# A change to a kernel

A Trainium2 kernel in raw Bass. Each change is traced through the code before it is run; then its result is given, and at the end why.

## The inputs

The reference program's inputs, by name, type and shape:

~~~text
x: float32 [2, 512, 512]
ctx_2048: float32 [2, 1024, 512]
mask_BxS2_bk0: bool [2, 1024]
L0_attn_wq: float32 [512, 2048]
L0_attn_wk: float32 [512, 512]
L0_attn_wv: float32 [512, 128]
L0_attn_wo: float32 [512, 512]
L0_ffn_Wg: float32 [2, 512, 8]
L0_ffn_bg: float32 [2, 8]
L0_ffn_Wup: float32 [6, 512, 256]
L0_ffn_bup: float32 [6, 256]
L0_ffn_Wsw: float32 [6, 256, 256]
L0_ffn_bsw: float32 [6, 256]
L0_ffn_Wdn: float32 [6, 256, 512]
L0_ffn_bdn: float32 [6, 512]
L0_ffn_Wsu: float32 [512, 512]
L0_ffn_bsu: float32 [512]
L0_ffn_Wsa: float32 [256, 256]
L0_ffn_bsa: float32 [256]
L0_ffn_Wsd: float32 [512, 512]
L0_ffn_bsd: float32 [512]
L1_attn_W_Q: float32 [16, 512, 128]
L1_attn_W_K: float32 [16, 512, 128]
L1_attn_W_V: float32 [16, 512, 128]
L1_attn_W_O: float32 [16, 128, 512]
L1_attn_b_Q: float32 [16, 128]
L1_attn_b_K: float32 [16, 128]
L1_attn_b_V: float32 [16, 128]
L1_attn_b_O: float32 [512]
L1_ffn_W1: float32 [7, 512, 512]
L1_ffn_Wg: float32 [7, 512, 512]
L1_ffn_W2: float32 [7, 512, 512]
L1_ffn_Ws1: float32 [512, 512]
L1_ffn_Wsg: float32 [512, 512]
L1_ffn_Ws2: float32 [512, 512]
L1_ffn_gate_w: float32 [512, 7]
L1_ffn_gate_b: float32 [7]
L1_ffn_biases: float32 [7]
~~~

## The kernel

This version passes the check below. Parts that the changes do not touch are left out, as marked.

~~~python
from contextlib import ExitStack
import numpy as np
import concourse.bass as bass
from concourse import mybir
ALU = mybir.AluOpType
ACT = mybir.ActivationFunctionType
AX = mybir.AxisListType
F32 = mybir.dt.float32
F16 = mybir.dt.float16
F32R = mybir.dt.float32r
BF16 = mybir.dt.bfloat16
U8 = mybir.dt.uint8
I32 = mybir.dt.int32
P = 128
B, S, D = 2, 512, 512
# ... lines 16 to 19 left out
CT = S2 // P
H = 16
DQK = 128
KVH = 4
REP = H // KVH
DV = D // H
# ... lines 26 to 30 left out
XS = 2.0 ** 5
WS = 2.0 ** 8
PS_ = 2.0 ** 10
# ... lines 34 to 76 left out
class Norm:
    LATE = 3
    def __init__(self, c, ctx, ready, banks, to=None, norm=True, X=None, store=False):
        self.c, self.ready, self.banks, self.norm, self.to_dram = c, ready, banks, norm, store
        self.X = c.X if X is None else X
        self.XTh, self.XTl, self.scale = to or (c.XTh, c.XTl, XS)
# ... lines 83 to 108 left out
    def normalize(self, dve, t):
# ... lines 110 to 113 left out
        nc.vector.tensor_scalar(self.X[:, t, :], self.X[:, t, :], self.mv[:, t, 0:1], self.rstd[:, t:t + 1],
                                ALU.subtract, ALU.mult).then_inc(self.normed, 1)
    def bank(self, t):
        return self.c.PS[:, self.banks[t % len(self.banks)], :]
    def turn(self, pe, t):
        if self.norm:
            pe.wait_ge(self.normed, t + 1)
        else:
            pe.wait_ge(*self.ready(t))
        need(pe, self.xt_lo, t + 1 - len(self.banks))
        for k in range(KD):
            cols = slice(k * P, (k + 1) * P)
            last = pe.transpose(self.bank(t)[:, cols], self.X[:, t, cols], self.c.ident[:])
        last.then_inc(self.turned, 1)
    def high(self, act, t):
        act.wait_ge(self.turned, t + 1)
        self.c.nc.scalar.activation(self.XTh[:, :, t * P:(t + 1) * P], self.bank(t).rearrange("p (k q) -> p k q", k=KD),
                                    ACT.Copy, scale=self.scale).then_inc(self.xt_hi, 1)
    def low(self, dve, t):
        part = (slice(None), slice(None), slice(t * P, (t + 1) * P))
        dve.wait_ge(self.xt_hi, t + 1)
        self.c.nc.vector.scalar_tensor_tensor(out=self.XTl[part], in0=self.bank(t).rearrange("p (k q) -> p k q", k=KD),
                                              scalar=self.scale, in1=plain(self.XTh[part]), op0=ALU.mult,
                                              op1=ALU.subtract).then_inc(self.xt_lo, 1)
# ... lines 138 to 149 left out
    def pe_step(self, pe, t):
        if not self.to_dram and 2 <= t < NT + 2:
            self.turn(pe, t - 2)
# ... lines 153 to 189 left out
class Gate:
    BANK = 5
    def __init__(self, c, ctx, W, wg, bias, n, top, selection_bias=None, xt=None):
        self.c, self.W, self.wg, self.bias, self.n, self.top, self.selection_bias = c, W, wg, bias, n, top, selection_bias
        self.XTh, self.XTl, self.xs = xt or (c.XTh, c.XTl, XS)
# ... lines 195 to 240 left out
    def copy(self, act):
        for b in range(B):
            act.wait_ge(self.products_done, b + 1)
            self.c.nc.scalar.activation(self.gT[:, b, :], self.c.PS[0:self.n, 6 + b, :], ACT.Copy,
                                        scale=1.0 / (self.xs * self.wsc)).then_inc(self.copied, 1)
# ... lines 246 to 248 left out
    def split(self, dve):
# ... lines 250 to 253 left out
        nc.vector.scalar_tensor_tensor(out=self.wl[:], in0=self.w32[:], scalar=self.wsc, in1=plain(self.wh[:]),
                                       op0=ALU.mult, op1=ALU.subtract).then_inc(self.gate_parts, 1)
    def choose(self, dve):
# ... lines 257 to 270 left out
        nc.vector.tensor_tensor(E[:], G[:], over_e(m), ALU.subtract).then_inc(self.shifted, 1)
# ... lines 272 to 290 left out
        link(nc.vector.scalar_tensor_tensor(out=E[:], in0=rank[:], scalar=float(self.top), in1=E[:],
# ... lines 292 to 296 left out
def phase_ffn1(c, W, gate, **end):
    nc = c.nc
    with ExitStack() as ctx:
# ... lines 300 to 343 left out
        def split_lo(dve, e, q, ch):
            i, k = divmod(ch, KD)
            dve.wait_ge(w_hi, CH * e + ch + 1)
            nc.vector.scalar_tensor_tensor(out=wl[q][i][:, k, :], in0=st[i][:, k, :], scalar=WS,
                                           in1=wh[q][i][:, k, :], op0=ALU.mult, op1=ALU.subtract).then_inc(w_lo, 1)
# ... lines 349 to 386 left out
        def _(act):
            def g_part(e, m):
# ... lines 389 to 391 left out
                nc.scalar.activation(at(Gh, m), g32[:, m % 2, :], ACT.Copy).then_inc(g_hi, 1)
            def body(e):
                for m in range(UP):
# ... lines 395 to 397 left out
                    nc.scalar.activation(s32[:, m % 2, :], c.PS[:, 2 * (m % 2), :], ACT.Silu,
                                         scale=1.0 / (XS * WS)).then_inc(silu_done, 1)
# ... lines 400 to 410 left out
        def _(dve):
            def g_part(e, m):
                dve.wait_ge(g_hi, UP * e + m + 1)
                nc.vector.tensor_tensor(at(Gl, m), g32[:, m % 2, :], at(Gh, m), ALU.subtract).then_inc(g_lo, 1)
            def body(e, q, more):
                for m in range(UP):
# ... lines 417 to 422 left out
                    mine = range(CH * m // UP, CH * (m + 1) // UP) if more else ()
# ... lines 424 to 430 left out
                for t in range(NT):
# ... lines 432 to 436 left out
                    if not more:
# ... lines 438 to 446 left out
            nc.vector.tensor_scalar(ws[:], W[:], 1.0 / (XS * WS), None, ALU.mult).then_inc(ws_done, 1)
# ... lines 448 to 457 left out
def phase_ffn0(c, W, gate, src, res, dst, **end):
# ... lines 459 to 461 left out
    with ExitStack() as ctx:
# ... lines 463 to 535 left out
        def _(pool):
            def split_lo(e, q, ch):
                pool.wait_ge(w_hi, CH * e + ch + 1)
                nc.gpsimd.tensor_tensor(piece(wl[q], ch), piece(st, ch), plain(piece(wh[q], ch)),
                                        ALU.subtract).then_inc(w_lo, 1)
            def body(e, q, more):
                if more:
                    for ch in range(CH):
                        split_lo(e + 1, 1 - q, ch)
                for m in (0, 2):
                    pool.wait_ge(g_hi, UP * e + m + 1)
                    nc.gpsimd.tensor_tensor(at(Gl, m), g32[:, m, :], plain(at(Gh, m)), ALU.subtract).then_inc(g_lo, 1)
# ... lines 548 to 617 left out
        def _(act):
            def g_part(e, m):
# ... lines 620 to 622 left out
                nc.scalar.activation(at(Gh, m), g32[:, m, :], ACT.Copy).then_inc(g_hi, 1)
            def body(e):
# ... lines 625 to 635 left out
                if isinstance(e, int) and e == 0:
                    act.wait_ge(wt_turned, 1)
                    nc.scalar.activation(WT[:].rearrange("e t p -> e (t p)"),
                                         c.PS[0:NE, 4:6, :].rearrange("e a b -> e (a b)"), ACT.Copy).then_inc(wt_done, 1)
# ... lines 640 to 658 left out
        def _(dve):
            def g_part(e, m):
                dve.wait_ge(g_hi, UP * e + m + 1)
                nc.vector.tensor_tensor(at(Gl, m), g32[:, m, :], plain(at(Gh, m)), ALU.subtract).then_inc(g_lo_dve, 1)
            def body(e, q, more):
                first = isinstance(e, int) and e == 0
                if more and not first:
                    for ch in range(CH):
                        split_hi(dve, e + 1, 1 - q, ch)
                for m in range(UP):
                    dve.wait_ge(h_hi, UP * e + m + 1)
                    nc.vector.tensor_tensor(at(Hl, m), h32[:, m, :], plain(at(Hh, m)), ALU.subtract).then_inc(h_lo, 1)
                if more and first:
# ... lines 672 to 682 left out
                if first:
                    for t in range(NT):
                        dve.wait_ge(biases_done, t + 1)
                        nc.vector.scalar_tensor_tensor(out=dst[:, t, :], in0=src[:, t, :], scalar=float(res),
# ... lines 687 to 689 left out
                for t in range(NT):
# ... lines 691 to 695 left out
                    if not more:
# ... lines 697 to 707 left out
def phase_attn1(c, **end):
    nc = c.nc
    GH = 4
    NG = H // GH
    U = GH * B
    EARLY = NT - 2
    SC = 1.0 / float(np.sqrt(DQK)) / (XS * XS)
    with ExitStack() as ctx:
# ... lines 716 to 720 left out
        bq = sb("bq", [P, 3, H], F32)
# ... lines 722 to 742 left out
        v_done, v_hi, v_lo = sem("v_done"), sem("v_hi"), sem("v_lo")
# ... lines 744 to 774 left out
        def _(pool):
            def z_part(g, u, uu):
# ... lines 777 to 779 left out
                nc.gpsimd.tensor_tensor(Zl[:, hh, to], z32[:, uu % 2, :], Zh[:, hh, to], ALU.subtract).then_inc(z_lo, 1)
# ... lines 781 to 787 left out
        def _(pe):
# ... lines 789 to 812 left out
            def turn(u, half):
                for qt in (2 * half, 2 * half + 1):
                    pe.wait_ge(norm_done, QT * u + qt + 1)
                    need(pe, pt_lo, QT * u + qt - 1)
                    for kt in range(qt + 1):
                        last = pe.transpose(c.PS[:, 4 + qt % 2, kt * P:(kt + 1) * P], Pr[:, qt, kt * P:(kt + 1) * P],
                                            c.ident[:])
                    last.then_inc(t_done, 1)
# ... lines 821 to 850 left out
            def v_tile(g, t):
# ... lines 852 to 855 left out
                else:
                    pe.wait_ge(v_lo, NT * g + t - 3)
# ... lines 858 to 862 left out
            def body(g):
# ... lines 864 to 871 left out
                for uu in range(U - 1):
# ... lines 873 to 878 left out
                    if uu == 0:
                        pe.wait_ge(v_lo, NT * (g + 1))
                    turn(u, 0)
# ... lines 882 to 884 left out
                    turn(u, 1)
# ... lines 886 to 891 left out
                turn(u, 0)
                output(g, 0)
                turn(u, 1)
# ... lines 895 to 907 left out
        def _(act):
            def head_bias(i, g, hh):
                return bq[:, i, GH * g + hh:GH * g + hh + 1] if isinstance(g, int) else bq[:, i, bass.ds(GH * g + hh, 1)]
            def qk(g, u, uu, j):
# ... lines 912 to 916 left out
                nc.scalar.activation(q32[:, q, j, :], c.PS[:, j, :], ACT.Identity, bias=head_bias(j, g, hh),
                                     scale=1.0 / WS).then_inc(qk_act, 1)
                nc.scalar.activation(Qh[:, q, j, :], c.PS[:, j, :], ACT.Identity, bias=head_bias(j, g, hh),
                                     scale=1.0 / WS).then_inc(qk_act, 1)
            def z_out(g, u, uu):
# ... lines 922 to 927 left out
                nc.scalar.activation(z32[:, uu % 2, :], c.PS[:, 6 + uu % 2, :], ACT.Identity,
                                     bias=head_bias(2, g, hh), scale=1.0 / PS_).then_inc(z_act, 1)
                nc.scalar.activation(Zh[:, hh, b * S:(b + 1) * S], c.PS[:, 6 + uu % 2, :], ACT.Identity,
                                     bias=head_bias(2, g, hh), scale=1.0 / PS_).then_inc(z_act, 1)
            def v_part(g, t):
# ... lines 933 to 935 left out
                nc.scalar.activation(Vh[:, t, :], c.PS[:, 4 + t % 4, :], ACT.Copy, scale=1.0 / WS).then_inc(v_hi, 1)
            def exp(u, uu, qt):
# ... lines 938 to 941 left out
                nc.scalar.activation(Pr[:, qt, 0:w], c.PS[:, 2 + qt % 2, 0:w], ACT.Exp, bias=nbias[:, i:i + 1],
                                     scale=SC, accum_out=rsum[:, i:i + 1]).then_inc(exp_done, 1)
            def turned(u, uu, qt):
# ... lines 945 to 947 left out
                nc.scalar.activation(PTh[:, uu % 2, 0:qt + 1, qt * P:(qt + 1) * P],
                                     c.PS[:, 4 + qt % 2, 0:(qt + 1) * P].rearrange("p (k q) -> p k q", q=P),
                                     ACT.Copy, scale=PS_).then_inc(pt_hi, 1)
# ... lines 951 to 983 left out
        def _(dve):
            def qk_lo_part(u, uu, j):
                q = uu % 2
                dve.wait_ge(qk_act, 4 * u + 2 * j + 2)
                nc.vector.tensor_tensor(Ql[:, q, j, :], q32[:, q, j, :], Qh[:, q, j, :], ALU.subtract).then_inc(qk_lo, 1)
# ... lines 989 to 997 left out
            def weight_lo(g, i):
                dve.wait_ge(w_hi, 4 * g + i + 1)
                flat = lambda a: a[:].rearrange("p k n -> p (k n)")
                nc.vector.scalar_tensor_tensor(out=flat(wl[i]), in0=flat(st[i]), scalar=WS, in1=flat(wh[i]),
                                               op0=ALU.mult, op1=ALU.subtract).then_inc(w_lo, 1)
            def add_output(g, t):
                dve.wait_ge(o_done, NT * g + t + 1)
                need(dve, added, NT * (g - 1) + t + 1)
                nc.vector.scalar_tensor_tensor(out=c.X[:, t, :], in0=c.PS[:, t % 2, :], scalar=1.0 / (XS * WS),
# ... lines 1007 to 1017 left out
            def v_part(g, t):
                dve.wait_ge(v_hi, NT * g + t + 1)
                nc.vector.scalar_tensor_tensor(out=Vl[:, t, :], in0=c.PS[:, 4 + t % 4, :], scalar=1.0 / WS,
                                               in1=Vh[:, t, :], op0=ALU.mult, op1=ALU.subtract).then_inc(v_lo, 1)
# ... lines 1022 to 1028 left out
            def turned(u, uu, qt):
                dve.wait_ge(pt_hi, QT * u + qt + 1)
                part = (slice(None), uu % 2, slice(0, qt + 1), slice(qt * P, (qt + 1) * P))
                nc.vector.scalar_tensor_tensor(
                    out=PTl[part], in0=c.PS[:, 4 + qt % 2, 0:(qt + 1) * P].rearrange("p (k q) -> p k q", q=P),
                    scalar=PS_, in1=PTh[part], op0=ALU.mult, op1=ALU.subtract).then_inc(pt_lo, 1)
            def body(g, more):
# ... lines 1036 to 1043 left out
                for uu in range(U):
# ... lines 1045 to 1068 left out
                    if uu in (3, 4) and more:
                        (weight_hi if uu == 3 else weight_lo)(g + 1, 0)
                for t in range(1, NT):
                    add_output(g, t)
                    if not more:
# ... lines 1074 to 1081 left out
            nc.vector.tensor_scalar(bq[:], bq[:], XS, None, ALU.mult).then_inc(const_done, 1)
# ... lines 1083 to 1091 left out
def phase_attn0(c, **end):
    nc = c.nc
    U = REP * B
    TL = U + B
    SC = 1.0 / float(np.sqrt(DQK)) / (XS * XS)
    NS = 3
    TURNS = [(0, 1), (2,), (3,)]
    NTU = len(TURNS)
    def turn_columns(j):
        first = SO0[TURNS[j][0]]
        return first, first + sum(SP0[qt] for qt in TURNS[j])
    def tiles(uu):
        b, hh = divmod(uu, REP)
        first = b * (REP + 1)
        return [first, first + 1] if hh == 0 else [first + 1 + hh]
    def ahead(g, uu, d, more):
        if uu + d < U:
            return [(g, uu + d)]
        return [(g + 1, uu + d - U)] if more else []
    with ExitStack() as ctx:
        sb = lambda name, shape, dt: c.sb(ctx, name, shape, dt)
        sem = lambda name: c.sem(ctx, name)
        wq32 = sb("wq32", [P, KD, REP * DQK], F32)
        wk32 = sb("wk32", [P, KD, DQK], F32)
        wv32 = sb("wv32", [P, KD, KVH * DV], F32)
        wo32 = sb("wo32", [P, KD, D], F32)
        wh = sb("wh", [P, KVH, REP + 1, KD, DQK], F16)
        wl = sb("wl", [P, KVH, REP + 1, KD, DQK], F16)
        wvh, wvl = sb("wvh", [P, KD, KVH * DV], F16), sb("wvl", [P, KD, KVH * DV], F16)
# ... lines 1121 to 1124 left out
        Vh, Vl = sb("Vh", [P, NT, KVH * DV], F16), sb("Vl", [P, NT, KVH * DV], F16)
# ... lines 1126 to 1139 left out
        v_done, v_hi, v_lo = sem("v_done"), sem("v_hi"), sem("v_lo")
# ... lines 1141 to 1150 left out
        def block_of(w, g, hh, cols=slice(0, DQK)):
# ... lines 1152 to 1175 left out
        def _(pool):
            def rotate(g, uu):
                for tl in tiles(uu):
                    n = TL * g + tl
                    b, hh = divmod(tl, REP + 1)
# ... lines 1181 to 1186 left out
                    nc.gpsimd.tensor_tensor(lo, r32[:, q, :], hi, ALU.subtract).then_inc(r_lo, 1)
            def body(g, more):
                for uu in range(U):
                    for a in ahead(g, uu, 1, more):
# ... lines 1191 to 1197 left out
        def _(pe):
            def project(g, uu):
                for tl in tiles(uu):
                    n = TL * g + tl
                    b, hh = divmod(tl, REP + 1)
                    pe.wait_ge(w_lo, 2 * (REP + 1) * g + 2 * (hh + 1))
# ... lines 1204 to 1218 left out
            def scores(g, uu, qt):
                u = U * g + uu
                b, hh = divmod(uu, REP)
# ... lines 1222 to 1233 left out
            def turn(g, uu, j):
                u = U * g + uu
                pe.wait_ge(exp_done, QT * u + TURNS[j][-1] + 1)
                need(pe, pt_lo, NTU * u + j - 1)
                first, _ = turn_columns(j)
                for qt in TURNS[j]:
                    for i in range(len(KT0[qt])):
                        to = SO0[qt] - first + i * P
                        last = pe.transpose(c.PS[:, 4 + (NTU * uu + j) % 2, to:to + P], Pr[:, qt, i * P:(i + 1) * P],
                                            c.ident[:])
                last.then_inc(t_done, 1)
            def values(g, uu):
                u = U * g + uu
                b = uu // REP
# ... lines 1248 to 1250 left out
                for qt in range(QT):
                    for i, kt in enumerate(KT0[qt]):
                        part = slice(SO0[qt] + i * P, SO0[qt] + (i + 1) * P)
                        vh, vl = value_columns(g, b * QT + kt)
                        last = products(pe, c.PS[:, 6, qt * DV:(qt + 1) * DV],
# ... lines 1256 to 1258 left out
            def value_columns(g, t):
                if isinstance(g, int):
                    return Vh[:, t, g * DV:(g + 1) * DV], Vl[:, t, g * DV:(g + 1) * DV]
                return Vh[:, t, bass.ds(g * DV, DV)], Vl[:, t, bass.ds(g * DV, DV)]
            pe.wait_ge(wv_lo, 1)
            for t in range(NT):
                need(pe, v_lo, t - 3)
                for k in range(KD):
                    tok = slice(t * P, (t + 1) * P)
                    last = products(pe, c.PS[:, 4 + t % 4, 0:KVH * DV], (c.XTh[:, k, tok], c.XTl[:, k, tok]),
                                    (wvh[:, k, :], wvl[:, k, :]), start=(k == 0), stop=(k == KD - 1))
                last.then_inc(v_done, 1)
            def turn_z(t):
                pe.wait_ge(z_out, U * KVH - (REP if t < QT else 0))
# ... lines 1273 to 1276 left out
            def output(t):
                pe.wait_ge(zt_lo, t + 1)
                need(pe, added, t - 1)
                for k in range(KD):
                    tok = slice(t * P, (t + 1) * P)
                    last = products(pe, c.PS[:, t % 2, :], (ZTh[:, k, tok], ZTl[:, k, tok]), (woh[:, k, :], wol[:, k, :]),
                                    start=(k == 0), stop=(k == KD - 1))
                last.then_inc(o_done, 1)
            def body(g, more):
                for uu in range(U):
                    scores(g, uu, 0)
                    scores(g, uu, 1)
                    for a in ahead(g, uu, 1, more):
                        rotate(*a)
                    for a in ahead(g, uu, 2, more):
                        project(*a)
# ... lines 1293 to 1303 stand in the diff
            pe.wait_ge(v_lo, NT)
            rotate(0, 0)
            project(0, 1)
            body(0, True)
            with pe.Fori(1, KVH - 1) as g:
                body(g, True)
            body(KVH - 1, False)
            pe.wait_ge(pt_lo, NTU * U * KVH)
            turn_z(0)
            turn_z(1)
            values(KVH - 1, U - 1)
            pe.wait_ge(wo_lo, 1)
            for t in range(NT):
                output(t)
                if t + 2 < NT:
                    turn_z(t + 2)
# ... lines 1320 to 1324 left out
        def _(act):
            def a_parts(g, uu):
                for tl in tiles(uu):
# ... lines 1328 to 1330 left out
                    nc.scalar.activation(Ah[:, tl % 2, :], c.PS[:, tl % 2, :], ACT.Copy, scale=1.0 / WS).then_inc(a_hi, 1)
            def rotated(g, uu):
                for tl in tiles(uu):
                    n = TL * g + tl
                    b, hh = divmod(tl, REP + 1)
                    act.wait_ge(r_sum, n + 1)
                    need(act, s_done, QT * (U * g + uu - (REP if hh == 0 else 1)))
                    nc.scalar.activation(Kh[:, b, :] if hh == 0 else Qh[:, uu % 2, :], r32[:, tl % 2, :],
                                         ACT.Copy).then_inc(r_hi, 1)
            for t in range(NT):
                act.wait_ge(v_done, t + 1)
                nc.scalar.activation(Vh[:, t, :], c.PS[:, 4 + t % 4, 0:KVH * DV], ACT.Copy, scale=1.0 / WS).then_inc(v_hi, 1)
            def exp(u, uu, qt):
# ... lines 1344 to 1347 left out
                nc.scalar.activation(Pr[:, qt, 0:w], c.PS[:, 2 + qt % 2, 0:w], ACT.Exp, bias=nbias[:, i:i + 1],
                                     scale=SC, accum_out=rsum[:, i:i + 1]).then_inc(exp_done, 1)
            def turned(u, uu, j):
# ... lines 1351 to 1353 left out
                first, last = turn_columns(j)
                nc.scalar.activation(PTh[:, uu % 2, first:last], c.PS[:, 4 + (NTU * uu + j) % 2, 0:last - first],
                                     ACT.Copy, scale=PS_).then_inc(pt_hi, 1)
            def body(g, more):
                for uu in range(U):
# ... lines 1359 to 1361 left out
                    for a in ahead(g, uu, 1, more):
# ... lines 1363 to 1367 left out
                    for a in ahead(g, uu, 2, more):
# ... lines 1369 to 1377 left out
            for t in range(NT):
                act.wait_ge(zt_done, t + 1)
                nc.scalar.activation(ZTh[:, :, t * P:(t + 1) * P], c.PS[:, 4 + t % 2, :].rearrange("p (k q) -> p k q", k=KD),
                                     ACT.Copy, scale=XS).then_inc(zt_hi, 1)
# ... lines 1382 to 1386 left out
        def _(dve):
            def weights(g, hh):
                if hh < 2:
                    dve.wait_ge(wk_in if hh == 0 else wq_in, 16 * (g + 1))
                for o in range(2):
                    src = wk32[:, :, o::2] if hh == 0 else wq32[:, :, (hh - 1) * DQK + o:hh * DQK:2]
                    hi, lo = (block_of(w, g, hh, slice(o * 64, o * 64 + 64)) for w in (wh, wl))
                    nc.vector.tensor_scalar(hi, src, WS, None, ALU.mult).then_inc(w_hi, 1)
                    dve.wait_ge(w_hi, 2 * (REP + 1) * g + 2 * hh + o + 1)
                    nc.vector.scalar_tensor_tensor(out=lo, in0=src, scalar=WS, in1=hi,
                                                   op0=ALU.mult, op1=ALU.subtract).then_inc(w_lo, 1)
            def a_parts(g, uu):
                for tl in tiles(uu):
                    n = TL * g + tl
                    dve.wait_ge(a_hi, n + 1)
                    nc.vector.scalar_tensor_tensor(out=Al[:, tl % 2, :], in0=c.PS[:, tl % 2, :], scalar=1.0 / WS,
                                                   in1=Ah[:, tl % 2, :], op0=ALU.mult, op1=ALU.subtract).then_inc(a_lo, 1)
# ... lines 1404 to 1417 left out
            def outputs(g, uu):
                u = U * g + uu
                b, hh = divmod(uu, REP)
# ... lines 1421 to 1423 left out
                first = (REP * g + hh) * DV
                cols = slice(first, first + DV) if isinstance(g, int) else bass.ds(first, DV)
                nc.vector.scalar_tensor_tensor(
                    out=Z[:, b * QT:(b + 1) * QT, cols], in0=c.PS[:, 6, 0:QT * DV].rearrange("p (q e) -> p q e", q=QT),
                    scalar=1.0 / (PS_ * XS), in1=rinv[:, i:i + QT].unsqueeze(2).broadcast_to([P, QT, DV]),
# ... lines 1429 to 1436 left out
            def turned(u, uu, j):
                dve.wait_ge(pt_hi, NTU * u + j + 1)
                first, last = turn_columns(j)
                nc.vector.scalar_tensor_tensor(
                    out=PTl[:, uu % 2, first:last], in0=c.PS[:, 4 + (NTU * uu + j) % 2, 0:last - first], scalar=PS_,
                    in1=PTh[:, uu % 2, first:last], op0=ALU.mult, op1=ALU.subtract).then_inc(pt_lo, 1)
            def body(g, more):
                for uu in range(U):
                    u = U * g + uu
                    maximum(u, uu, 0)
                    maximum(u, uu, 1)
                    for a in ahead(g, uu, 1, more):
                        sines(*a)
                    maximum(u, uu, 2)
                    maximum(u, uu, 3)
                    turned(u, uu, 0)
                    turned(u, uu, 1)
                    for a in ahead(g, uu, 2, more):
                        a_parts(*a)
                    if uu > 0:
                        outputs(g, uu - 1)
                    elif not isinstance(g, int) or g > 0:
# ... lines 1459 to 1466 stand in the diff
                dve.wait_ge(wo_in, 16)
                nc.vector.tensor_scalar(woh[:], wo32[:], WS, None, ALU.mult).then_inc(wo_hi, 1)
                dve.wait_ge(wo_hi, 1)
                nc.vector.scalar_tensor_tensor(out=wol[:], in0=wo32[:], scalar=WS, in1=woh[:],
                                               op0=ALU.mult, op1=ALU.subtract).then_inc(wo_lo, 1)
            def z_part(t):
                part = (slice(None), slice(None), slice(t * P, (t + 1) * P))
                dve.wait_ge(zt_hi, t + 1)
                nc.vector.scalar_tensor_tensor(out=ZTl[part], in0=c.PS[:, 4 + t % 2, :].rearrange("p (k q) -> p k q", k=KD),
                                               scalar=XS, in1=ZTh[part], op0=ALU.mult, op1=ALU.subtract).then_inc(zt_lo, 1)
            dve.wait_ge(wv_in, 16)
            nc.vector.tensor_scalar(wvh[:], wv32[:], WS, None, ALU.mult).then_inc(wv_hi, 1)
            dve.wait_ge(wv_hi, 1)
            nc.vector.scalar_tensor_tensor(out=wvl[:], in0=wv32[:], scalar=WS, in1=wvh[:],
                                           op0=ALU.mult, op1=ALU.subtract).then_inc(wv_lo, 1)
            weights(0, 0)
            for t in range(NT):
                dve.wait_ge(v_hi, t + 1)
                nc.vector.scalar_tensor_tensor(out=Vl[:, t, :], in0=c.PS[:, 4 + t % 4, 0:KVH * DV], scalar=1.0 / WS,
                                               in1=Vh[:, t, :], op0=ALU.mult, op1=ALU.subtract).then_inc(v_lo, 1)
            weights(0, 1)
# ... lines 1488 to 1491 left out
            weights(0, 2)
            sines(0, 0)
            a_parts(0, 1)
            weights(0, 3)
            weights(0, 4)
# ... lines 1497 to 1503 left out
            for t in range(NT):
# ... lines 1505 to 1507 left out
                nc.vector.scalar_tensor_tensor(out=c.X[:, t, :], in0=c.PS[:, t % 2, :], scalar=1.0 / (XS * WS),
# ... lines 1509 to 1511 left out
def phase_cross0(c, **end):
    nc = c.nc
    SC = 1.0 / float(np.sqrt(D)) / (XS * XS)
    NC = B * CT
    with ExitStack() as ctx:
# ... lines 1517 to 1541 left out
        def _(sp):
# ... lines 1543 to 1547 left out
            for b in range(B):
                sp.wait_ge(ct_lo, CT * (b + 1))
# ... lines 1550 to 1554 left out
        def _(pe):
# ... lines 1556 to 1574 left out
            def turn(t):
                pe.wait_ge(exp_done, t + 1)
                need(pe, pt_lo, t)
                for k in range(CT):
                    last = pe.transpose(c.PS[:, 4 + k // 4, (k % 4) * P:(k % 4 + 1) * P], Pr[:, t % 2, k * P:(k + 1) * P],
                                        c.ident[:])
                last.then_inc(t_done, 1)
            def values(t):
                pe.wait_ge(pt_lo, t + 1)
                need(pe, added, t - 1)
                for k in range(CT):
                    at = (t // QT) * CT + k
                    last = products(pe, c.PS[:, 6 + t % 2, :], (PTh[:, t % 2, k * P:(k + 1) * P], PTl[:, t % 2, k * P:(k + 1) * P]),
                                    (Ch[:, at, :], Cl[:, at, :]), start=(k == 0), stop=(k == CT - 1))
# ... lines 1589 to 1593 left out
            for t in range(NT):
                if t + 1 < NT:
                    scores(t + 1)
                turn(t)
# ... lines 1598 to 1600 left out
            if not norm.to_dram:
                for t in range(NT):
                    norm.turn(pe, t)
        @block.scalar
        def _(act):
            for t in range(NC):
                act.wait_ge(ct_done, t + 1)
                nc.scalar.activation(CTh[:, :, t // CT, (t % CT) * P:(t % CT + 1) * P],
                                     c.PS[:, t % 2, :].rearrange("p (k q) -> p k q", k=KD),
                                     ACT.Copy, scale=XS).then_inc(ct_hi, 1)
                nc.scalar.activation(Ch[:, t, :], C32[:, t, :], ACT.Copy, scale=XS).then_inc(c_hi, 1)
            for t in range(NT):
# ... lines 1613 to 1615 left out
                nc.scalar.activation(Pr[:, q, :], c.PS[:, 2 * q:2 * q + 2, :].rearrange("p a b -> p (a b)"), ACT.Exp,
                                     bias=nbias[:, q:q + 1], scale=SC, accum_out=rsum[:, q:q + 1]).then_inc(exp_done, 1)
                act.wait_ge(t_done, t + 1)
                need(act, z_done, t - 1)
                nc.scalar.activation(PTh[:, q, :], c.PS[:, 4:6, :].rearrange("p a b -> p (a b)"), ACT.Copy,
                                     scale=PS_).then_inc(pt_hi, 1)
# ... lines 1622 to 1627 left out
        def _(dve):
            dve.wait_ge(m_in, 16)
            nc.vector.tensor_scalar(mrow[:], m8[0:1], 1.0, -NEG, ALU.subtract, ALU.mult).then_inc(m_done, 1)
# ... lines 1631 to 1633 left out
            nc.vector.tensor_scalar(valid[:], valid[:], 1.0 / (PS_ * XS), None, ALU.mult).then_inc(v_done, 1)
            for t in range(NC):
                dve.wait_ge(ct_hi, t + 1)
                to = (slice(None), slice(None), t // CT, slice((t % CT) * P, (t % CT + 1) * P))
                nc.vector.scalar_tensor_tensor(out=CTl[to], in0=c.PS[:, t % 2, :].rearrange("p (k q) -> p k q", k=KD),
                                               scalar=XS, in1=CTh[to], op0=ALU.mult, op1=ALU.subtract).then_inc(ct_lo, 1)
                dve.wait_ge(c_hi, t + 1)
                nc.vector.scalar_tensor_tensor(out=Cl[:, t, :], in0=C32[:, t, :], scalar=XS, in1=Ch[:, t, :],
                                               op0=ALU.mult, op1=ALU.subtract).then_inc(c_lo, 1)
# ... lines 1643 to 1655 left out
            for t in range(NT):
# ... lines 1657 to 1662 left out
                nc.vector.scalar_tensor_tensor(out=PTl[:, q, :], in0=c.PS[:, 4:6, :].rearrange("p a b -> p (a b)"),
                                               scalar=PS_, in1=PTh[:, q, :], op0=ALU.mult, op1=ALU.subtract).then_inc(pt_lo, 1)
# ... lines 1665 to 1679 left out
def phase_cross1(c, **end):
    nc = c.nc
    SC = 1.0 / float(np.sqrt(DV)) / (XS * XS)
    OFF = S2 - S
    K0 = OFF // P
    R = 3 * DV
    MS = 32.0
    N = B * H
    GS = 4
    LEAD = GS + 2
    VW = 2 * DV + 1
    SLOTS = 4
    RING = CT + 4
    ON_POOL = (1, 3, 5, 6)
    with ExitStack() as ctx:
        sb = lambda name, shape, dt: c.sb(ctx, name, shape, dt)
        sem = lambda name: c.sem(ctx, name)
        KS = [sb(f"KS{b}", [P, H, S2], F16) for b in range(B)]
        QS = [sb(f"QS{b}", [P, H, S], F16) for b in range(B)]
        P32 = sb("P32", [P, SLOTS, S], F32)
        V = sb("V", [P, B * CT, H, VW], F16)
        tri32, triT32 = sb("tri32", [P, P], F32), sb("triT32", [P, P], F32)
        tri, triT = sb("tri", [P, P], BF16), sb("triT", [P, P], BF16)
        comb = sb("comb", [VW, DV + 1], F32)
        M = sb("M", [P, B, QT, H], F32)
        mt = sb("mt", [GS, S], F32)
        mh, ml = sb("mh", [GS, S], F16), sb("ml", [GS, S], F16)
        PTh, PTl = sb("PTh", [P, RING, S], F16), sb("PTl", [P, RING, S], F16)
        Zs = sb("Zs", [VW, 2, S], F32)
        rinv = sb("rinv", [P, QT], F32)
        z = sb("z", [P, 2, QT, DV], F32)
        stack_in = [sem(f"stack{g}_in") for g in range(N // GS)]
        const_in, const_done = sem("const_in"), sem("const_done")
        ctx_in = [sem(f"ctx{i}_in") for i in range(SLOTS)]
        v_hi, v_lo = sem("v_hi"), sem("v_lo")
        ones_done = sem("ones_done")
        s_done, max_done = sem("s_done"), sem("max_done")
        m_turned, m_shift, m_hi, m_lo, m_in = sem("m_turned"), sem("m_shift"), sem("m_hi"), sem("m_lo"), sem("m_in")
        e_done, exp_done = sem("e_done"), sem("exp_done")
        lo_dve, lo_pool = sem("lo_dve"), sem("lo_pool")
        z_done, z_copied, c_done = sem("z_done"), sem("z_copied"), sem("c_done")
# ... lines 1721 to 1726 stand in the diff
        def wait_lo(engine, n, kt):
            on_pool = kt in ON_POOL
            mine = [k for k in range(CT) if (k in ON_POOL) == on_pool]
            engine.wait_ge(lo_pool if on_pool else lo_dve, len(mine) * n + mine.index(kt) + 1)
        def first_query(kt):
            return max(kt - K0, 0) * P
        def turn_group(n):
            m = n + LEAD - 1
            return m // GS if m % GS == GS - 1 and GS <= m < N else None
        def low_part(engine, ops, n, kt, done):
            cols = slice(first_query(kt), S)
            engine.wait_ge(exp_done, CT * n + kt + 1)
            ops.tensor_tensor(PTl[:, (CT * n + kt) % RING, cols], P32[:, kt % SLOTS, cols], PTh[:, (CT * n + kt) % RING, cols],
                                 ALU.subtract).then_inc(done, 1)
        @block.sync
        def _(sp):
            def stacks(b):
                for h4 in range(4):
                    rows = slice(h4 * DV, (h4 + 1) * DV)
                    for n, (qp, kp) in enumerate(((c.XTh, 0), (c.XTh, 1), (c.XTl, 0))):
                        to = slice(n * DV, (n + 1) * DV)
                        sp.dma_start(QS[b][to, h4::4, :], qp[rows, :, b * S:(b + 1) * S]).then_inc(stack_in[b * 4 + h4], 16)
                        src = c.ctxT[kp][b].rearrange("(k f p) s -> f p k s", f=4, p=DV)[h4]
                        sp.dma_start(KS[b][to, h4::4, :], src).then_inc(stack_in[b * 4 + h4], 16)
            def shift_rows(g):
                b, h4 = divmod(g, H // GS)
                sp.wait_ge(m_lo, g + 1)
                sp.dma_start(QS[b][R:R + 1, h4::4, :], mh[:]).then_inc(m_in, 16)
                sp.dma_start(QS[b][R + 1:R + 2, h4::4, :], ml[:]).then_inc(m_in, 16)
            for to, name in ((tri32, "c_tri"), (triT32, "c_triT"), (comb, "c_comb")):
                sp.dma_start(to[:], c.inp[name]).then_inc(const_in, 16)
            stacks(0)
            for t in range(B * CT):
                need(sp, v_lo, t - SLOTS + 1)
                sp.dma_start(P32[:, t % SLOTS, :], c.inp["ctx"][t // CT, (t % CT) * P:(t % CT + 1) * P, :]).then_inc(ctx_in[t % SLOTS], 16)
            shift_rows(0)
            stacks(1)
            for g in range(1, N // GS):
                shift_rows(g)
            norm.store(sp)
        @block.gpsimd
# ... lines 1768 to 1776 stand in the diff
                pool.wait_ge(z_out, n + 1)
                x = c.X[:, b * QT:(b + 1) * QT, h * DV:(h + 1) * DV]
                nc.gpsimd.tensor_tensor(x, x, z[:, n % 2], ALU.add).then_inc(added, 1)
            for n in range(N + 2):
                if n < N:
                    for kt in ON_POOL:
                        low_part(pool, nc.gpsimd, n, kt, lo_pool)
                if n >= 2:
                    add(n - 2)
        @block.tensor
        def _(pe):
            def max_tile(n, qt):
                b, h, _ = head(n)
                i = QT * n + qt
                if qt == 0 and n % GS == 0:
                    pe.wait_ge(stack_in[n // GS], 16 * 6)
                need(pe, max_done, i - 1)
                w = OFF + (qt + 1) * P
                lhs = QS[b][0:R, h, qt * P:(qt + 1) * P]
                pe.matmul(c.PS[:, 2 * (i % 2), :], lhs, KS[b][0:R, h, 0:512], start=True, stop=True)
                pe.matmul(c.PS[:, 2 * (i % 2) + 1, 0:w - 512], lhs, KS[b][0:R, h, 512:w], start=True, stop=False,
                          skip_group_check=True)
                pe.matmul(c.PS[:, 2 * (i % 2) + 1, w - 512 - P:w - 512], c.identb[:], tri[:], start=False, stop=True,
                          skip_group_check=True).then_inc(s_done, 1)
            def turn_maxima(g):
                b, h = divmod(GS * g, H)
                pe.wait_ge(max_done, QT * GS * (g + 1))
                need(pe, z_out, GS * (g + 1) - LEAD - 1)
                for qt in range(QT):
                    last = pe.transpose(c.PS[0:GS, 7, qt * P:(qt + 1) * P], M[:, b, qt, h:h + GS], c.ident[:])
                last.then_inc(m_turned, 1)
# ... lines 1808 to 1813 stand in the diff
                q0 = first_query(kt)
                bank = c.PS[:, 4 + i % 2, :]
                last = pe.matmul(bank[:, q0:S], KS[b][0:R + 2, h, kt * P:(kt + 1) * P], QS[b][0:R + 2, h, q0:S],
                                 start=True, stop=(kt < K0), skip_group_check=True)
                if kt >= K0:
                    last = pe.matmul(bank[:, q0:q0 + P], c.identb[:], triT[:], start=False, stop=True,
                                     skip_group_check=True)
                last.then_inc(e_done, 1)
            def value_tile(n, kt):
                b, h, _ = head(n)
                wait_lo(pe, n, kt)
                if kt == 0:
                    need(pe, z_copied, n)
                cols = slice(first_query(kt), S)
                v, slot = V[:, b * CT + kt, h, :], (CT * n + kt) % RING
                pe.matmul(c.PS[0:VW, 6, cols], v, PTh[:, slot, cols], start=(kt == 0), stop=False,
                          skip_group_check=True)
                last = pe.matmul(c.PS[0:VW, 6, cols], v, PTl[:, slot, cols], start=False, stop=(kt == CT - 1),
                                 skip_group_check=True)
                last.then_inc(z_done, 1)
            def combine(n):
                pe.wait_ge(z_copied, n + 1)
                need(pe, z_out, n)
                pe.wait_ge(m_shift, 1 + sum(turn_group(i) is not None for i in range(n + 2)))
                for qt in range(QT):
                    last = pe.matmul(c.PS[:, 7, qt * (DV + 1):(qt + 1) * (DV + 1)], Zs[:, n % 2, qt * P:(qt + 1) * P],
                                     comb[:], start=True, stop=True, skip_group_check=True)
                last.then_inc(c_done, 1)
            pe.wait_ge(const_done, 2)
            pe.wait_ge(const_in, 48)
            for n in range(LEAD):
                for qt in range(QT):
# ... lines 1846 to 1852 stand in the diff
                    if n < N:
                        exp_tile(n, kt)
                    if kt % 2 == 1 and n + LEAD < N:
                        max_tile(n + LEAD, kt // 2)
                    if 1 <= n <= N:
                        value_tile(n - 1, kt)
                    if kt == 3 and n >= 2:
                        combine(n - 2)
                    if kt == 5 and turn_group(n) is not None:
                        turn_maxima(turn_group(n))
            if not norm.to_dram:
                for t in range(NT):
                    norm.turn(pe, t)
        @block.scalar
        def _(act):
            for t in range(B * CT):
# ... lines 1869 to 1874 stand in the diff
                    act.wait_ge(z_done, CT * (n - 1))
                    need(act, c_done, n - 3)
                    nc.scalar.activation(Zs[:, n % 2, :], c.PS[0:VW, 6, :], ACT.Copy).then_inc(z_copied, 1)
                if n == N:
                    for t in range(QT):
                        norm.root(act, t)
                for kt in range(CT if n < N else 0):
                    i = CT * n + kt
                    cols = slice(first_query(kt), S)
                    act.wait_ge(e_done, i + 1)
                    if i >= SLOTS:
                        wait_lo(act, *divmod(i - SLOTS, CT))
                    need(act, z_done, i + 1 - RING)
                    nc.scalar.activation(P32[:, kt % SLOTS, cols], c.PS[:, 4 + i % 2, cols], ACT.Exp, scale=SC)
                    nc.scalar.activation(PTh[:, i % RING, cols], c.PS[:, 4 + i % 2, cols], ACT.Exp,
                                         scale=SC).then_inc(exp_done, 1)
# ... lines 1891 to 1896 left out
        def _(dve):
# ... lines 1898 to 1904 left out
                                        AX.X, ALU.max).then_inc(max_done, 1)
            def shift_parts(g):
                dve.wait_ge(m_turned, g + 1)
                nc.vector.tensor_scalar(mt[:], c.PS[0:GS, 7, :], 1.0 / MS, -float(np.log(PS_)) / SC / MS,
                                        ALU.mult, ALU.add).then_inc(m_shift, 1)
                dve.wait_ge(m_shift, g + 1)
                need(dve, m_in, 32 * g)
                nc.vector.tensor_copy(mh[:], mt[:]).then_inc(m_hi, 1)
                dve.wait_ge(m_hi, g + 1)
                nc.vector.tensor_tensor(ml[:], mt[:], mh[:], ALU.subtract).then_inc(m_lo, 1)
            def output(n):
                dve.wait_ge(c_done, n + 1)
                need(dve, added, n - 1)
                bank = c.PS[:, 7, 0:QT * (DV + 1)].rearrange("p (q e) -> p q e", q=QT)
                need(dve, z_out, n)
                nc.vector.reciprocal(rinv[:].unsqueeze(2), bank[:, :, DV:DV + 1]).then_inc(inv_done, 1)
# ... lines 1921 to 1932 stand in the diff
            for n in range(LEAD):
                for qt in range(QT):
# ... lines 1935 to 1941 stand in the diff
                        low_part(dve, nc.vector, n, kt, lo_dve)
                    if kt % 2 == 1 and n + LEAD < N:
                        max_tile(n + LEAD, kt // 2)
                    if kt == 4 and n >= 2:
                        output(n - 2)
                    if kt == 6 and turn_group(n) is not None:
                        shift_parts(turn_group(n))
                if H + 4 <= n < H + 4 + QT:
                    norm.moments(dve, n - H - 4)
                if n == N:
                    for t in range(QT):
                        norm.normalize(dve, t)
            for t in range(QT, NT):
                norm.moments(dve, t)
                if t > QT:
# ... lines 1957 to 1961 left out
def mixture_of_two_rounds(c, W, first, gate0, gate1, **end):
    with ExitStack() as ctx:
        c.wide = (c.sb(ctx, "XRh", [P, KD, B * S], F32R), c.sb(ctx, "XRl", [P, KD, B * S], F32R), 1.0)
        first(c.wide)
# ... lines 1966 to 1984 left out
def constants():
    i, j = np.arange(S)[:, None], np.arange(S)[None, :]
    seen = ((j <= i) & (j > i - WIN)) | ((j < FRONT) & (j <= i - WIN))
    window = np.where(seen, 0.0, NEG)
    causal = np.where(np.tril(np.ones((P, P))) > 0, 0.0, NEG)
    freq = 1.0 / 10000.0 ** (np.arange(0, DQK, 2).astype(np.float32) / DQK)
    angle = np.outer(np.arange(S, dtype=np.float32), freq).T
    half = np.eye(DQK // 2)
    zero = np.zeros_like(half)
    out = {
        "c_ident": np.eye(P),
        "c_below": np.tril(np.ones((8, 8)), -1),
        "c_tri": causal,
        "c_triT": causal.T,
        "c_comb": np.eye(2 * DV + 1)[:, np.r_[0:DV, 2 * DV]] + np.eye(2 * DV + 1, k=-DV)[:, :DV + 1] * (np.arange(DV + 1) < DV),
        "c_mask0": np.concatenate([window[q * P:(q + 1) * P, k * P:(k + 1) * P] for q in range(QT) for k in KT0[q]], 1),
        "c_cos": np.concatenate([np.cos(angle)] * 2),
        "c_sin": np.concatenate([np.sin(angle)] * 2),
        "c_rot": np.block([[zero, half], [-half, zero]]),
    }
    return {k: np.ascontiguousarray(v, dtype=np.float32) for k, v in out.items()}
def laid_out(v):
    v = {k: np.asarray(a) for k, a in v.items()}
# ... lines 2008 to 2010 left out
    twice = lambda a: np.stack([a, a])
    out = {
        "x": v["x"].reshape(B * S, D),
        "ctx": v["ctx_2048"],
        "mask": np.ascontiguousarray(v["mask_BxS2_bk0"]).view(np.int32),
        "attn0_wq": v["L0_attn_wq"].reshape(D, KVH, REP * DQK).transpose(1, 0, 2),
# ... lines 2017 to 2021 left out
        "ffn0_Wup": np.concatenate([v["L0_ffn_Wup"], v["L0_ffn_Wsu"].reshape(D, 2, E0).transpose(1, 0, 2)]),
        "ffn0_Wsw": np.concatenate([v["L0_ffn_Wsw"], twice(v["L0_ffn_Wsa"])]),
        "ffn0_Wdn": np.concatenate([v["L0_ffn_Wdn"], v["L0_ffn_Wsd"].reshape(2, E0, D)]),
        "ffn0_bup": by_tile(np.concatenate([v["L0_ffn_bup"], v["L0_ffn_bsu"].reshape(2, E0)])),
        "ffn0_bsw": by_tile(np.concatenate([v["L0_ffn_bsw"], twice(v["L0_ffn_bsa"])])),
        "ffn0_bdn": np.concatenate([v["L0_ffn_bdn"], v["L0_ffn_bsd"][None], np.zeros((1, D), np.float32)]),
        "attn1_WQ": v["L1_attn_W_Q"], "attn1_WK": v["L1_attn_W_K"],
        "attn1_WV": v["L1_attn_W_V"], "attn1_WO": v["L1_attn_W_O"],
        "attn1_bT": np.stack([v["L1_attn_b_Q"].T, v["L1_attn_b_K"].T, v["L1_attn_b_V"].T], 1),
        "attn1_bO": v["L1_attn_b_O"],
        "gate1_w": v["L1_ffn_gate_w"], "gate1_b": v["L1_ffn_gate_b"], "gate1_sel": v["L1_ffn_biases"],
        "ffn1_W1": np.concatenate([v["L1_ffn_W1"], v["L1_ffn_Ws1"][None]]),
        "ffn1_Wg": np.concatenate([v["L1_ffn_Wg"], v["L1_ffn_Wsg"][None]]),
        "ffn1_W2": np.concatenate([v["L1_ffn_W2"], v["L1_ffn_Ws2"][None]]),
    }
    return {k: np.ascontiguousarray(a) for k, a in out.items()}
# ... lines 2038 to 2050 left out
~~~

## The check

Each version is built for the chip and then run in the instruction-level simulator with its race detector on. The run must end, and the outputs must be finite and agree with the reference within bounds. A version can fail by a data race, a semaphore race, a deadlock, NaN or inf, wrong values, a read of memory that it has not written, or a refusal by the build. The simulator fills memory that was never written with NaN and refuses most reads of bytes that still belong to an earlier tile.

## Change 1, to the kernel above

~~~diff
--- before.py
+++ after.py
@@ -1293,11 +1293,11 @@
                     scores(g, uu, 2)
                     scores(g, uu, 3)
                     turn(g, uu, 0)
-                    turn(g, uu, 1)
                     if uu > 0:
                         values(g, uu - 1)
                     elif not isinstance(g, int) or g > 0:
                         values(g - 1, U - 1)
+                    turn(g, uu, 1)
                     turn(g, uu, 2)
             project(0, 0)
             pe.wait_ge(const_done, 2)
@@ -1459,8 +1459,8 @@
                         outputs(g - 1, U - 1)
                     inverse(u, uu)
                     turned(u, uu, 2)
-                    if more and uu <= REP:
-                        weights(g + 1, uu)
+                    for hh in {0: (0,), 1: (1,), 4: (2, 3), 5: (4,)}.get(uu, ()) if more else ():
+                        weights(g + 1, hh)
                     if not more and uu == U - 2:
                         output_weights()
             def output_weights():
@@ -1721,6 +1721,7 @@
         inv_done, z_out, added = sem("inv_done"), sem("z_out"), sem("added")
         norm = Norm(c, ctx, lambda t: (added, H * (t // QT + 1)), (0, 1, 2, 3), **end)
         block = ctx.enter_context(nc.Block())
+        two_shifts = float(np.full(2, -MS, np.float16).view(np.float32)[0])
         def head(n):
             b, i = divmod(n, H)
             return b, i // GS + 4 * (i % GS), i
@@ -1768,9 +1769,14 @@
         def _(pool):
             nc.gpsimd.memset(V[:, :, :, 2 * DV:VW], XS).then_inc(ones_done, 1)
             pool.wait_ge(ones_done, 1)
-            nc.gpsimd.memset(KS[0][R:P, :, :], -MS).then_inc(ones_done, 1)
+            nc.gpsimd.memset(KS[0][R:P].bitcast(F32), two_shifts).then_inc(ones_done, 1)
             pool.wait_ge(ones_done, 2)
-            nc.gpsimd.memset(KS[1][R:P, :, :], -MS).then_inc(ones_done, 1)
+            for t in range(B * CT):
+                pool.wait_ge(v_hi, 2 * t + 2)
+                nc.gpsimd.tensor_tensor(V[:, t, :, DV:2 * DV], P32[:, t % SLOTS, :].rearrange("p (h e) -> p h e", h=H),
+                                        V[:, t, :, 0:DV], ALU.subtract).then_inc(v_lo, 1)
+            pool.wait_ge(v_lo, B * CT)
+            nc.gpsimd.memset(KS[1][R:P].bitcast(F32), two_shifts).then_inc(ones_done, 1)
             pool.wait_ge(ones_done, 3)
             def add(n):
                 b, h, _ = head(n)
@@ -1808,6 +1814,8 @@
             def exp_tile(n, kt):
                 b, h, _ = head(n)
                 i = CT * n + kt
+                if n == H and kt == 0:
+                    pe.wait_ge(ones_done, 3)
                 if kt == 0 and n % GS == 0:
                     pe.wait_ge(m_in, 32 * (n // GS + 1))
                 need(pe, exp_done, i - 1)
@@ -1846,7 +1854,7 @@
                     max_tile(n, qt)
                 if n == GS:
                     turn_maxima(0)
-            pe.wait_ge(ones_done, 3)
+            pe.wait_ge(ones_done, 2)
             pe.wait_ge(v_lo, B * CT)
             for n in range(N + 2):
                 for kt in range(CT):
@@ -1869,6 +1877,7 @@
                 act.wait_ge(ctx_in[t % SLOTS], 16 * (t // SLOTS + 1))
                 nc.scalar.activation(V[:, t, :, 0:DV], P32[:, t % SLOTS, :].rearrange("p (h e) -> p h e", h=H),
                                      ACT.Copy, scale=XS).then_inc(v_hi, 1)
+                nc.scalar.activation(P32[:, t % SLOTS, :], P32[:, t % SLOTS, :], ACT.Copy, scale=XS).then_inc(v_hi, 1)
             act.wait_ge(v_lo, B * CT)
             for n in range(N + 2):
                 if n >= 2:
@@ -1921,12 +1930,6 @@
                 dve.wait_ge(inv_done, n + 1)
                 nc.vector.tensor_tensor(z[:, n % 2], bank[:, :, 0:DV], rinv[:].unsqueeze(2).broadcast_to([P, QT, DV]),
                                         ALU.mult).then_inc(z_out, 1)
-            def value_lows(first, last):
-                for t in range(first, last):
-                    dve.wait_ge(v_hi, t + 1)
-                    nc.vector.scalar_tensor_tensor(out=V[:, t, :, DV:2 * DV],
-                                                   in0=P32[:, t % SLOTS, :].rearrange("p (h e) -> p h e", h=H), scalar=XS,
-                                                   in1=V[:, t, :, 0:DV], op0=ALU.mult, op1=ALU.subtract).then_inc(v_lo, 1)
             dve.wait_ge(const_in, 48)
             nc.vector.tensor_copy(tri[:], tri32[:]).then_inc(const_done, 1)
             nc.vector.tensor_copy(triT[:], triT32[:]).then_inc(const_done, 1)
@@ -1935,7 +1938,6 @@
                     max_tile(n, qt)
                 if n == GS:
                     shift_parts(0)
-                value_lows(B * CT * n // LEAD, B * CT * (n + 1) // LEAD)
             for n in range(N + 2):
                 for kt in range(CT):
                     if n < N and kt not in ON_POOL:
~~~

### Trace

1. Hunks in order.
- attn0 PE: `turn(g, uu, 1)` moves behind `values(...)`. Touches PSUM banks 4/5 and 6, `t_done`, `pt_lo`.
- attn0 DVE: weight blocks hh 0..4 go to uu 0, 1, 4, 4, 5 instead of 0..4. Touches `wh`, `wl`, `w_hi`, `w_lo`, `wk32`, `wq32`.
- cross1: new constant `two_shifts`.
- cross1 Pool: the KS memsets write fp32 words. Sixteen new `tensor_tensor` calls make the V low parts; the KS[1] memset comes after them. Touches V, P32, KS, `v_hi`, `v_lo`, `ones_done`.
- cross1 PE: the wait for `ones_done` 3 moves to `exp_tile(H, 0)`; 2 is waited for before the main loop.
- cross1 ACT: a second activation per t scales P32 in place and increments `v_hi`.
- cross1 DVE: `value_lows` and its calls go.

2. Hunk 1, deadlock? PE now runs turn 0, values(uu-1), turn 1, turn 2. DVE runs `turned(u, uu, 0)`, `turned(u, uu, 1)`, a_parts, `outputs(g, uu - 1)`, inverse, `turned(u, uu, 2)`. DVE's turned(1) thus waits through ACT for a turn that follows values(uu-1). The question is whether values(uu-1) needs anything behind turned(1).
The inputs of values(uu-1) are PTh/PTl of unit u-1, whose last part is DVE's `turned(u-1, ., 2)`, the end of the previous trip. ACT must have served that part before this trip, because DVE reaches `maximum(u, uu, 0)` only after it. Bank 6 must be free of unit u-2, which `outputs` consumed in trip u-1, before turned(2). The exact waits of `values` are left out. The data it uses is ready at trip start, so the move closes no cycle.

3. Hunk 1, banks. Turn j uses bank `4 + (NTU * uu + j) % 2` with `need(pe, pt_lo, NTU * u + j - 1)`. For u = 1: j=0 bank 5 needs 2; j=1 bank 4 needs 3; j=2 bank 5 needs 4. These guards are unchanged and each names the turn two back. `values` writes bank 6 alone. `t_done` keeps its order 0, 1, 2. At uu = 0 of g = 0 no values call exists and the order is as before. After the last body, `values(KVH - 1, U - 1)` is untouched.

4. Hunk 2, counts. `weights` waits `w_hi` at `2*(REP+1)*g + 2*hh + o + 1`, which needs hh in order 0, 1, 2, 3, 4. The dictionary gives uu 0: 0; 1: 1; 4: 2, 3; 5: 4. All five occur once, in order; U = 8, so uu 4 and 5 exist. Each call's `w_hi` wait is for its own increment.

5. Hunk 2, consumers. `project(g+1, 0)` runs at uu = 6 (`ahead` with d = 2); tiles 0 and 1, hh 0 and 1, need 4 increments of the new group, made at uu 0 and 1. At uu = 7, hh = 2 needs 6, made at uu 4. In the next group at uu = 0, hh = 3 needs 8, and at uu = 1, hh = 4 needs 10; both were made by uu 5. PE needs nothing earlier than DVE gives.
`wh` has a KVH dimension and `block_of` takes g. Its body is left out, but already before the change the group g+1 blocks were written while units of g were still projected. The staging reload is on left-out queue lines. It can only begin later by about one unit, and the next wait for `wq_in` is at uu 1 of the following group, so nothing it needs stands behind that wait.

6. `two_shifts`. fp16 -32 is 0xD000, so two of them are 0xD000D000, a finite fp32 near -8.6e9, held exactly through a Python float. `KS[0][R:P]` is [32, 16, 1024] fp16 from partition 96; as fp32 it is [32, 16, 512], contiguous and 4-byte aligned if the tensor is, with an even row. The Trainium skill's SBUF page asks for alignment to the element size only. A memset of that word leaves -32 in both halves, the value the old memset wrote. Rows 0:96 are written by DMA and stay disjoint.

7. Pool's new operation. in0 is P32 fp32 [128, 16, 32], in1 is V fp16 columns 0:32 of 65, out is V columns 32:64. All in SBUF, all starting at partition 0; fp16 at any 2-byte address is allowed. GpSimd touches no PSUM here. Old value: XS*x - hi. New: (XS*x) - hi with XS = 32, an exact scaling. The results agree.

8. `v_hi` counts. For t = 0 Pool waits 2, for t = 7 it waits 16, for t = 15 it waits 32. ACT increments twice per t, V first and P32 second, so 2t+2 covers both writes. All increments come from one engine, so no other increment meets the wait. The removed DVE wait `v_hi, t + 1` was the other printed user in this phase and it goes with its block.

9. P32 slots. The load for t waits `need(sp, v_lo, t - SLOTS + 1)`; t = 4 waits 1, meaning Pool finished t = 0. Pool had waited for both activations, so the DMA overwrites a slot nobody holds. `ctx_in` per slot waits 16, 32, 48, 64. Later, ACT's `act.wait_ge(v_lo, B * CT)` stands before the exps write P32.

10. ACT's in-place activation. The first reads P32 slot t and writes V; the second reads and writes the same P32 slot, with no wait between. Is that a race? The second takes its input from DMA, already waited for, not from the first, so there is no read-after-write. What remains is a write after a read on the same engine. The Trainium skill's TensorE page states that ACT is strict FIFO; its ScalarE page says back-to-back ACTIVATEs overlap by about 93 ns, so this is not full serialization. The second's elements follow the first's down one in-order pipe, and its write at any address trails its own read of that address, which trails the first's read. The measured VectorE hazards are stale reads after writes, not this case. Yet `need(dve, z_out, n)` before `reciprocal(rinv...)` is a wait of just this kind on DVE, so a strict detector could object. This is the residual doubt; the data order itself holds.

11. Cross1 cycles. SP: stacks(0), sixteen ctx loads paced by Pool, then `shift_rows(0)`. Pool: V memset, KS[0] memset, sixteen parts, KS[1] memset, then the main loop. Its parts need ACT's `v_hi`, ACT needs ctx loads, and those need earlier `v_lo`. DVE's prologue no longer waits on this chain and proceeds on `s_done`. `shift_rows(0)` needs `m_lo` from DVE after PE's turn_maxima(0), which depends on heads 0, 4, 8 and 12 of batch 0, already loaded by stacks(0). No wait returns on itself. Pool reaches `low_part` before PE's main loop requires `lo_pool`.

12. `ones_done`. PE waits 2 before the main loop: V ones and KS[0] rows are written. `exp_tile` reads `KS[b][0:R + 2]`; for n = 0..15, `head` gives b = 0. At n = 16, kt = 0, the wait for 3 precedes the first read of KS[1] rows 96:98. `max_tile` of batch 1, issued from n + LEAD = 16 on, reads only rows 0:R. `value_tile` reads V after `v_lo` 16 as before, which covers both halves. Pool waits between memsets, so 2 and 3 have fixed meanings.

13. Weighing. The order moves keep every counter's sequence, the new Pool loop is paced on both sides, and values are unchanged. The riskiest new access is ACT's in-place write to P32 right behind its own read; consumers are closed by `pool.wait_ge(v_hi, 2 * t + 2)`. A lesser uncertainty is the widening `bitcast`. The forecast is a pass, with a data race as the next likeliest outcome.

Verdict before the run: it passes the check (chance of passing: 77 in 100).

### Result

The version passed the check.

## Why change 1 passed

A near version failed with a data race:

~~~text
RaceCondition: Serialization hazard (Pool instruction with Q7 core 6 writing SBUF partitions 96-111 then Pool instruction with Q7 core 0 writing SBUF partitions 96-111): the earlier instruction is Pool instruction #247 and engine Pool is only synchronized with Pool instructions through #243 when the current instruction issues; two Q7 cores both reading, or both writing, the same 16 SBUF partitions at the same time can corrupt data and hang the Pool engine (seen on trn2 hardware). Make the Pool engine wait for the earlier instruction's completion before it issues the current one.
Earlier instruction:
[cut]
~~~

From that version to this one:

~~~diff
--- before.py
+++ after.py
@@ -1776,4 +1776,5 @@
                 nc.gpsimd.tensor_tensor(V[:, t, :, DV:2 * DV], P32[:, t % SLOTS, :].rearrange("p (h e) -> p h e", h=H),
                                         V[:, t, :, 0:DV], ALU.subtract).then_inc(v_lo, 1)
+            pool.wait_ge(v_lo, B * CT)
             nc.gpsimd.memset(KS[1][R:P].bitcast(F32), two_shifts).then_inc(ones_done, 1)
             pool.wait_ge(ones_done, 3)
~~~

The easiest place to break is Pool's prologue in cross1. The new `nc.gpsimd.tensor_tensor(V[:, t, :, DV:2 * DV], ...)` starts at partition 0 and covers 128 partitions, while `nc.gpsimd.memset(KS[1][R:P].bitcast(F32), two_shifts)` starts at partition R = 96. Cores are counted from an operand's start partition, so partitions 96-111 belong to core 6 in the first and to core 0 in the second. The buffers differ, V against KS, but the hazard concerns two cores both reading, or both writing, the same 16 partitions.

The line that keeps it right is `pool.wait_ge(v_lo, B * CT)`: Pool issues the memset only after all 16 parts have completed. The near version lacks exactly that line. Its message names core 6 writing 96-111, then core 0 writing 96-111, and says Pool was synchronized only through #243 when the earlier instruction was #247; the pair is likely the last `tensor_tensor` and the KS[1] memset. The rule comes from the message.

The other crossings are closed by `pool.wait_ge(ones_done, 1)` before the KS[0] memset, `pool.wait_ge(ones_done, 2)` after it, and `pool.wait_ge(ones_done, 3)` before the main loop.

On a chip. No chip run of this version is shown, and a pass in the simulator leaves that open.

The trace in hindsight. The forecast was right, but the deciding place was not examined: step 11 lists the memsets and the parts without asking which Q7 cores touch which partitions, and `pool.wait_ge(v_lo, B * CT)` is never tested. Step 12 says "Pool waits between memsets, so 2 and 3 have fixed meanings", which treats the waits as count keeping only. Step 13 is false in "The riskiest new access is ACT's in-place write to P32": it is the KS[1] memset at partition 96 behind the 128-partition parts.

The pass settles, for the checker, step 10's doubt about the in-place activation and step 13's about `bitcast`. Steps 2 and 5 rested partly on left-out lines: the waits of `values`, the body of `block_of` and the weight reloads.

To carry over. When a change puts Pool instructions with different start partitions next to each other, map each to its Q7 cores from the start partition and look for a completion wait between them, even if the buffers differ.
